# A change to a kernel

A Trainium2 kernel in raw Bass. Each change is traced through the code before it is run; then its result is given, and at the end why.

## The inputs

From the reference program:

~~~python
kernel_name = 'mk_seq_preln_d2_jaxref_r4_ee9c2b'
~~~

The reference program's inputs, by name, type and shape:

~~~text
L0_attn_x: float32 [8, 512, 512]
L0_attn_Wq: float32 [512, 512]
L0_attn_Wk: float32 [512, 512]
L0_attn_Wv: float32 [512, 512]
L0_attn_Wo: float32 [512, 512]
L0_ffn_gate_w: float32 [8, 512]
L0_ffn_w_gate: float32 [8, 256, 512]
L0_ffn_w_up: float32 [8, 256, 512]
L0_ffn_w_down: float32 [8, 512, 256]
L0_ffn_sh_gate: float32 [512, 512]
L0_ffn_sh_up: float32 [512, 512]
L0_ffn_sh_down: float32 [512, 512]
L0_ffn_se_gate_w: float32 [1, 512]
L1_attn_weight_qkv: float32 [1536, 512]
L1_attn_weight_out: float32 [512, 512]
L1_ffn_gate_w: float32 [512, 64]
L1_ffn_bias: float32 [64]
L1_ffn_w_gate: float32 [64, 512, 192]
L1_ffn_w_up: float32 [64, 512, 192]
L1_ffn_w_down: float32 [64, 192, 512]
L1_ffn_ws_gate: float32 [512, 192]
L1_ffn_ws_up: float32 [512, 192]
L1_ffn_ws_down: float32 [192, 512]
~~~

## The kernel

This version passes the check below. Parts that the changes do not touch are left out, as marked.

~~~python
from contextlib import ExitStack
import concourse.bass as bass
from concourse import mybir
F32 = mybir.dt.float32
I32 = mybir.dt.int32
U32 = mybir.dt.uint32
ALU = mybir.AluOpType
ACT = mybir.ActivationFunctionType
AX = mybir.AxisListType
P = 128
C = 512
CC = C // P
TOKENS = 4096
TILES = TOKENS // P
LN_EPS = 1e-5
BATCHES = 8
SEQ = TOKENS // BATCHES
# ... lines 18 to 25 left out
    def __init__(self, eng, sem, base=0):
        self.eng, self.sem, self.base, self.n = eng, sem, base, 0
# ... lines 28 to 32 left out
def constants(nc, ctx, ident, ones):
    set_up = ctx.enter_context(nc.semaphore("constants_set"))
    with nc.Block() as block:
        @block.gpsimd
        def _(pool):
            nc.gpsimd.memset(ident[:], 0.0).then_inc(set_up, 1)
# ... lines 39 to 53 left out
def first_attention(nc, x_dram, wq, wk, wv, wo, X, ident, ones):
    with ExitStack() as ctx:
        sb = lambda name, shape: ctx.enter_context(nc.sbuf_tensor(name, shape, F32))
        sem = lambda name: ctx.enter_context(nc.semaphore(name))
        ps = lambda name, shape: ctx.enter_context(nc.psum_tensor(name, shape, F32))
# ... lines 59 to 63 left out
        eps = sb("a_eps", [P, 1])
        shift = sb("a_shift", [P, 1])
        carrier = sb("a_carrier", [P, 4])
# ... lines 67 to 75 left out
        pj = ps("a_pj", [P, 2, SEQ])
# ... lines 77 to 85 left out
        pj_full = sem("a_pj_full")
        pj_taken = [sem("a_pj_taken0"), sem("a_pj_taken1")]
# ... lines 88 to 108 left out
        def _(pool):
            nc.gpsimd.memset(eps[:], LN_EPS).then_inc(zeroed, 1)
# ... lines 111 to 124 left out
        def _(pe):
            def bank_free(n, b):
                pe.wait_ge(pj_taken[n % 2], b * (T_PER // 2) + ST // 2 + n // 2)
            def transposes(b, first):
                pe.wait_ge(xn_ready, b + 1)
                for c in range(CC):
# ... lines 131 to 133 left out
                    elif c >= 2:
                        pe.wait_ge(pj_taken[c % 2], 1)
                    for i in range(ST):
                        ins = pe.transpose(pj[:, c % 2, P * i:P * (i + 1)], xn[:, i, P * c:P * (c + 1)], ident[:])
                    ins.then_inc(pj_full, 1)
            def project(u, b):
# ... lines 140 to 148 left out
                ins.then_inc(pj_full, 1)
# ... lines 150 to 173 left out
            def outputs(b, u):
                pe.wait_ge(attn_ready, (b + 1) * QUADS)
                for i in range(ST):
# ... lines 177 to 180 left out
                    ins.then_inc(pj_full, 1)
            def batch(b, last):
                for k in range(2):
                    pe.wait_ge(pj_taken[k], b * (T_PER // 2) + 2)
                for u in range(12):
                    project(u, b)
                for k in range(2):
                    pe.wait_ge(pj_taken[k], b * (T_PER // 2) + 8)
# ... lines 189 to 207 left out
        def _(act):
            def root(b):
                act.wait_ge(var_ready, b + 1)
                nc.scalar.activation(std[:], mean_var[:, :, 1], ACT.Sqrt, bias=eps[:]).then_inc(std_ready, 1)
            def take_xnT(b, c, n):
                act.wait_ge(pj_full, n)
                nc.scalar.copy(xnT[:, c, :], pj[:, c % 2, :]).then_inc(pj_taken[c % 2], 1)
            def batch(b, last):
                for u in range(0, 12, 2):
                    kind, j = divmod(u, 4)
                    act.wait_ge(pj_full, b * T_PER + 4 + u + 1)
                    if kind == 0:
                        nc.scalar.mul(qT[:, j, :], pj[:, 0, :], ATTN_SCALE).then_inc(pj_taken[0], 1)
                    elif kind == 1:
                        for r in range(4):
                            ins = nc.scalar.copy(kT[32 * r:32 * r + 32, 4 * j + r, :], pj[32 * r:32 * r + 32, 0, :])
                        ins.then_inc(pj_taken[0], 1)
                    else:
                        nc.scalar.copy(v[:, j, :], pj[:, 0, :]).then_inc(pj_taken[0], 1)
# ... lines 227 to 248 left out
        def _(dve):
# ... lines 250 to 261 left out
            def take_xnT(c, n):
                dve.wait_ge(pj_full, n)
                dve.tensor_copy(xnT[:, c, :], pj[:, 1, :]).then_inc(pj_taken[1], 1)
# ... lines 265 to 274 left out
            def batch(b, last):
                steps = Steps(dve, dve_steps, b * PER_TURN + 2)
                for u in range(1, 12, 2):
                    kind, j = divmod(u, 4)
                    dve.wait_ge(pj_full, b * T_PER + 4 + u + 1)
                    if kind == 0:
                        dve.tensor_scalar(qT[:, j, :], pj[:, 1, :], ATTN_SCALE, None, ALU.mult).then_inc(pj_taken[1], 1)
                    elif kind == 1:
                        for r in range(4):
                            ins = dve.tensor_copy(kT[32 * r:32 * r + 32, 4 * j + r, :], pj[32 * r:32 * r + 32, 1, :])
                        ins.then_inc(pj_taken[1], 1)
                    else:
                        dve.tensor_copy(v[:, j, :], pj[:, 1, :]).then_inc(pj_taken[1], 1)
# ... lines 288 to 294 left out
                for i in range(ST):
                    dve.wait_ge(pj_full, b * T_PER + 4 + (12 if last else 16) + i + 1)
                    xt = X[:, bass.ds(b * ST + i, 1), :].rearrange("p t c -> p (t c)")
                    dve.tensor_tensor(xt, xt, pj[:, i % 2, :], ALU.add).then_inc(pj_taken[i % 2], 1)
# ... lines 299 to 312 left out
GROUP = 4
GROUPS = TILES // GROUP
# ... lines 315 to 318 left out
def tile_row(X, t):
    return X[:, bass.ds(t, 1), :].rearrange("p t c -> p (t c)")
def group_rows(x, g):
    return x.rearrange("(t p) c -> p t c", p=P)[:, GROUP * g:GROUP * (g + 1), :]
def first_ffn_shared(nc, X, ident, ones, before, gate_w, sh_gate, sh_up, sh_down, w_gate, w_up, w13, xs, table,
                     weight_all, slot_all, tile_expert, tile_slot, w_p):
    with ExitStack() as ctx:
        sb = lambda name, shape, dt=F32: ctx.enter_context(nc.sbuf_tensor(name, shape, dt))
        sem = lambda name: ctx.enter_context(nc.semaphore(name))
        ps = lambda name, shape: ctx.enter_context(nc.psum_tensor(name, shape, F32))
        w_g, w_u, w_d = (w_p[:, :, C * j:C * (j + 1)] for j in range(3))
        w_route = sb("b_wroute", [P, CC, E1 + 1])
        eps = sb("b_eps", [P, 1])
        carrier = sb("b_carrier", [P, 8])
        empty = sb("b_empty", [P, SLOTS1 // P], U32)
        zrow = sb("b_zrow", [P, C])
# ... lines 335 to 372 left out
        pj = ps("b_pj", [P, 2, C])
# ... lines 374 to 382 left out
        pj_full = sem("b_pj_full")
        pj_taken = [sem("b_pj_taken0"), sem("b_pj_taken1")]
# ... lines 385 to 399 left out
        def _(sp):
# ... lines 401 to 404 left out
            sp.dma_start(table.rearrange("(p s) one -> p (s one)", p=P), empty[:]).then_inc(rows_zeroed, 16)
            sp.dma_start(xs[TOKENS:ROWS, :], zrow[:]).then_inc(rows_zeroed, 16)
# ... lines 407 to 410 left out
            for g in range(GROUPS):
                sp.wait_ge(xn_ready, g + 1)
                sp.dma_start(group_rows(xs[0:TOKENS, :], g), xn[:]).then_inc(xn_stored, 16)
            sp.wait_ge(xn_stored, 16 * GROUPS)
            sp.wait_ge(rows_zeroed, 32)
        @block.gpsimd
        def _(pool):
            nc.gpsimd.memset(eps[:], LN_EPS).then_inc(set_up, 1)
            nc.gpsimd.memset(total[:], 0.0).then_inc(set_up, 1)
            nc.gpsimd.memset(zrow[:], 0.0).then_inc(set_up, 1)
            nc.gpsimd.iota(empty[:], [[0, SLOTS1 // P]], base=TOKENS, channel_multiplier=0).then_inc(set_up, 1)
# ... lines 422 to 431 left out
            def turn(g):
                pool.wait_ge(slots_ready, g + 1)
                pool.wait_ge(carried, g)
                nc.gpsimd.tensor_tensor(carrier[:, 0:1], eps[:], eps[:], ALU.add).then_inc(carried, 1)
# ... lines 436 to 443 left out
            pool.wait_ge(scattered, 16 * GROUPS * GROUP * TOP1)
        PJ = 8
        @block.tensor
        def _(pe):
            def bank_free(u, g):
                pe.wait_ge(pj_taken[u % 2], g * (PJ // 2) + 2 + u // 2)
            def transposes(g, first):
                pe.wait_ge(xn_ready, g + 1)
                for c in range(CC):
                    if not first:
                        bank_free(c, g - 1)
                    elif c >= 2:
                        pe.wait_ge(pj_taken[c % 2], 1)
                    for i in range(GROUP):
                        ins = pe.transpose(pj[:, c % 2, P * i:P * (i + 1)], xn[:, i, P * c:P * (c + 1)], ident[:])
                    ins.then_inc(pj_full, 1)
            def group(g, last):
                for k in range(2):
                    pe.wait_ge(pj_taken[k], g * (PJ // 2) + 2)
                pe.wait_ge(chosen_ready, g)
                for i in range(GROUP):
                    for c in range(CC):
                        ins = pe.matmul(lg[:, i, :], xnT[:, c, P * i:P * (i + 1)], w_route[:, c, :],
                                        start=(c == 0), stop=(c == CC - 1))
                ins.then_inc(lg_full, 1)
                for f in range(HSC1):
                    pe.wait_ge(h_ready, g * HSC1 + f - 1) if f >= 1 else pe.wait_ge(h_ready, g * HSC1)
                    for k, w in ((0, w_g), (1, w_u)):
                        for c in range(CC):
                            ins = pe.matmul(up[:, 2 * (f % 2) + k, :], w[:, c, P * f:P * (f + 1)], xnT[:, c, :],
                                            start=(c == 0), stop=(c == CC - 1))
                    ins.then_inc(up_full, 1)
                pe.wait_ge(chosen_ready, g + 1)
                pe.wait_ge(slots_ready, g)
                for i in range(GROUP + 1):
                    for j in range(min(i + 1, GROUP)):
                        ins = pe.matmul(cnt[:, i, :], ones[:, P:2 * P] if j == i else ones[:, 0:P], chosen[:, j, :],
                                        start=(j == 0), stop=(j == min(i, GROUP - 1)))
                ins.then_inc(cnt_full, 1)
                if not last:
                    transposes(g + 1, False)
                pe.wait_ge(h_ready, (g + 1) * HSC1)
                for i in range(GROUP):
                    bank_free((0 if last else 4) + i, g)
                    for f in range(HSC1):
                        ins = pe.matmul(pj[:, i % 2, :], hT[:, f, P * i:P * (i + 1)], w_d[:, f, :],
                                        start=(f == 0), stop=(f == HSC1 - 1))
                    ins.then_inc(pj_full, 1)
# ... lines 492 to 498 left out
        def _(act):
            def root(g):
                act.wait_ge(var_ready, g + 1)
                nc.scalar.activation(std[:], mean_var[:, :, 1], ACT.Sqrt, bias=eps[:]).then_inc(std_ready, 1)
            def take_xnT(c, n):
                act.wait_ge(pj_full, n)
                nc.scalar.copy(xnT[:, c, :], pj[:, c % 2, :]).then_inc(pj_taken[c % 2], 1)
            def group(g, last):
                act.wait_ge(gap_ready, g + 1)
                nc.scalar.activation(gates[:], gap[:], ACT.Sigmoid).then_inc(gates_ready, 1)
                if not last:
                    root(g + 1)
                for f in range(HSC1):
                    act.wait_ge(up_full, g * HSC1 + f + 1)
                    act.wait_ge(h_ready, g * HSC1 + f - 1) if f >= 1 else act.wait_ge(h_ready, g * HSC1)
                    nc.scalar.activation(sil[:, f % 2, :], up[:, 2 * (f % 2), :], ACT.Silu).then_inc(sil_ready, 1)
                if not last:
                    for c in (0, 2):
                        take_xnT(c, g * PJ + 4 + c + 1)
# ... lines 518 to 522 left out
            with act.Fori(1, GROUPS - 1) as g:
                group(g, False)
            group(GROUPS - 1, True)
        @block.vector
        def _(dve):
            def normalise(g, steps, first):
                layernorm_tiles(dve, steps, lambda i: tile_row(X, g * GROUP + i), stats, mean_var, GROUP,
                                carrier[:, 4:5], eps[:]).then_inc(var_ready, 1)
# ... lines 531 to 535 left out
                for i in range(GROUP):
                    ins = dve.tensor_scalar(xn[:, i, :], tile_row(X, g * GROUP + i),
                                            mean_var[:, i, 0:1], rstd[:, i:i + 1], ALU.subtract, ALU.mult)
                ins.then_inc(xn_ready, 1)
            def take_xnT(c, n):
                dve.wait_ge(pj_full, n)
                dve.tensor_copy(xnT[:, c, :], pj[:, 1, :]).then_inc(pj_taken[1], 1)
            def choose(g, steps):
# ... lines 544 to 546 left out
                dve.tensor_copy(carrier[:, 5:6], eps[:])
# ... lines 548 to 551 left out
                dve.tensor_copy(carrier[:, 6:7], eps[:])
# ... lines 553 to 567 left out
            def place_slots(g, steps):
                steps.mark(dve.tensor_tensor(base[:], total[:], region[:], ALU.add))
                dve.wait_ge(cnt_full, g + 1)
                steps.wait()
                steps.mark(dve.tensor_tensor(place[:], cnt[:, 0:GROUP, :],
                                             base[:].unsqueeze(1).broadcast_to([P, GROUP, E1]), ALU.add))
                steps.mark(dve.tensor_tensor(total[:], total[:], cnt[:, GROUP, :], ALU.add))
                steps.wait()
                for k in range(TOP1):
                    ins = dve.tensor_tensor(picked[:, :, k, :], onehot[:, :, k, :], place[:], ALU.mult)
                steps.mark(ins)
                steps.wait()
                steps.mark(dve.tensor_reduce(slot_f[:], picked[:], AX.X, ALU.add))
                steps.wait()
                dve.wait_ge(scattered, g * (16 * GROUP * TOP1))
                dve.tensor_copy(token_now[:], token_id[:, bass.ds(g * GROUP, GROUP)])
                dve.tensor_copy(slot_all_f[:, bass.ds(g * GROUP, GROUP), :], slot_f[:])
                dve.tensor_copy(expert_all[:, bass.ds(g * GROUP, GROUP), :], best_f[:])
                dve.tensor_copy(slot_now[:], slot_f[:]).then_inc(slots_ready, 1)
                dve.wait_ge(gates_ready, g + 1)
                steps.mark(dve.tensor_copy(weight_all[:, bass.ds(g * GROUP, GROUP), :], gates[:, :, 0:TOP1]))
            PER_TURN = 13
            def group(g, last):
                steps = Steps(dve, steps_sem, g * PER_TURN + 2)
                choose(g, steps)
                if not last:
                    normalise(g + 1, steps, False)
                for f in range(HSC1):
                    dve.wait_ge(sil_ready, g * HSC1 + f + 1)
                    dve.tensor_tensor(hT[:, f, :], sil[:, f % 2, :], up[:, 2 * (f % 2) + 1, :], ALU.mult)\
                        .then_inc(h_ready, 1)
                place_slots(g, steps)
                assert steps.n == PER_TURN - (2 if last else 0), steps.n
                if not last:
                    for c in (1, 3):
                        take_xnT(c, g * PJ + 4 + c + 1)
                for i in range(GROUP):
                    dve.wait_ge(pj_full, g * PJ + 4 + (0 if last else 4) + i + 1)
                    dve.scalar_tensor_tensor(out=tile_row(X, g * GROUP + i), in0=pj[:, i % 2, :],
                                             scalar=gates[:, i, 2:3], in1=tile_row(X, g * GROUP + i),
                                             op0=ALU.mult, op1=ALU.add).then_inc(pj_taken[i % 2], 1)
                return steps
# ... lines 610 to 613 left out
            group(0, False)
            with dve.Fori(1, GROUPS - 1) as g:
                group(g, False)
            steps = group(GROUPS - 1, True)
# ... lines 618 to 641 left out
            steps.mark(dve.tensor_scalar(past[:], t_expert[:], float(TOKENS // P), None, ALU.mult))
# ... lines 643 to 663 left out
def first_ffn_experts(nc, ident, w13, w13_loaded, w2, w_down, xs, table, ys, tile_expert, tile_slot, w_qkv, w_p,
                      qkv_loaded):
    with ExitStack() as ctx:
        sb = lambda name, shape, dt=F32: ctx.enter_context(nc.sbuf_tensor(name, shape, dt))
        sem = lambda name: ctx.enter_context(nc.semaphore(name))
        ps = lambda name, shape: ctx.enter_context(nc.psum_tensor(name, shape, F32))
        ids = sb("c_ids", [P, 2, 1], U32)
# ... lines 671 to 676 left out
        carrier = sb("c_carrier", [P, 2])
# ... lines 678 to 683 left out
        gathered = [sem("c_gathered0"), sem("c_gathered1")]
# ... lines 685 to 702 left out
                for p in range(2):
                    tile(ii, p, "")
            for p in range(2):
                tile(PAIRS1 - 1, p, "last")
# ... lines 707 to 712 stand in the diff
            sp.dma_start(w_p[:], w_qkv.rearrange("(c p) o -> p c o", p=P)).then_inc(qkv_loaded, 16)
        @block.gpsimd
        def _(pool):
            def load_ids(ii, p, start):
                slot = pool.value_load(tile_slot[0:1, bass.ds(ii * 2 + p, 1)], min_val=0, max_val=SLOTS1 - P)
                if not start:
                    pool.wait_ge(gathered[p], ii * 16)
                pool.dma_start(ids[:, p, :], table[bass.ds(slot, P), :]).then_inc(ids_loaded[p], 16)
            def tile(ii, p, which):
# ... lines 722 to 727 left out
                nc.gpsimd.tensor_tensor(carrier[:, 0:1], ident[:, 0:1], ident[:, 0:1], ALU.add).then_inc(carried, 1)
                nc.gpsimd.indirect_dma_start(xg[:, p, :], None, xs,
                                             bass.IndirectOffsetOnAxis(ap=ids[:, p, :], axis=0)).then_inc(gathered[p], 16)
# ... lines 731 to 733 left out
        def _(pe):
            def turn_x(ii, p, start):
                pe.wait_ge(gathered[p], ii * 16 + 16)
                if not start:
                    pe.wait_ge(xgT_ready, ii * 2 + p - 1)
                for c in range(CC):
                    ins = pe.transpose(xp[:, p, P * c:P * (c + 1)], xg[:, p, P * c:P * (c + 1)], ident[:])
                ins.then_inc(x_turned, 1)
            def load_expert(ii, p):
                return pe.value_load(tile_expert[0:1, bass.ds(ii * 2 + p, 1)], min_val=0, max_val=E1 - 1)
            def turn_h(ii, p, start):
# ... lines 745 to 747 left out
                for f in range(HC1):
                    ins = pe.transpose(hp[:, p, P * f:P * (f + 1)], h[:, p, P * f:P * (f + 1)], ident[:])
                ins.then_inc(h_turned, 1)
            def down(ii, p, start, e):
# ... lines 752 to 754 left out
                for f in range(HC1):
                    ins = pe.matmul(yp[:, p, :], hT[:, p, P * f:P * (f + 1)],
                                    w2[:, bass.ds(e * HC1 + f, 1), :].rearrange("p a c -> p (a c)"),
                                    start=(f == 0), stop=(f == HC1 - 1))
                ins.then_inc(y_full, 1)
            def tile(ii, p, which):
# ... lines 761 to 768 left out
                for c in range(CC):
                    ins = pe.matmul(up[:, p, :], xgT[:, p, P * c:P * (c + 1)],
                                    w13[:, bass.ds(e * CC + c, 1), :].rearrange("p a f -> p (a f)"),
# ... lines 772 to 787 left out
        def _(act):
            def take_x(ii, p, start):
# ... lines 790 to 792 left out
                nc.scalar.copy(xgT[:, p, :], xp[:, p, :]).then_inc(xgT_ready, 1)
            def store(ii, p):
                act.wait_ge(y_ready, ii * 2 + p + 1)
                act.dma_start(ys[bass.ds(ii * (2 * P) + p * P, P), :], y[:, p, :]).then_inc(stored[p], 16)
# ... lines 797 to 843 left out
def second_attention(nc, X, ident, ones, ys, slot_all, weight_all, w_out, w_p, qkv_loaded):
    with ExitStack() as ctx:
        sb = lambda name, shape, dt=F32: ctx.enter_context(nc.sbuf_tensor(name, shape, dt))
        sem = lambda name: ctx.enter_context(nc.semaphore(name))
        ps = lambda name, shape: ctx.enter_context(nc.psum_tensor(name, shape, F32))
        w_o = sb("d_wo", [P, CC, C])
        minus_half = sb("d_minus_half", [P, 1])
        carrier = sb("d_carrier", [P, 4])
# ... lines 852 to 874 left out
        gathered = [sem("d_gathered0"), sem("d_gathered1")]
# ... lines 876 to 902 left out
        def _(pool):
            nc.gpsimd.memset(minus_half[:], -0.5).then_inc(set_up, 1)
            pool.wait_ge(set_up, 1)
            def gather(m, l, slots):
# ... lines 907 to 910 left out
                nc.gpsimd.tensor_tensor(carrier[:, 0:1], minus_half[:], minus_half[:], ALU.add).then_inc(carried, 1)
                for t in range(TOP1):
                    nc.gpsimd.indirect_dma_start(y[:, t, :], None, ys, bass.IndirectOffsetOnAxis(
                        ap=slot_now[:, l, t:t + 1], axis=0)).then_inc(gathered[l % 2], 16)
# ... lines 915 to 977 left out
        def _(act):
            def take_x(n, l):
                act.wait_ge(x_turned, n + 1)
                nc.scalar.copy(xnT[:, l % 2, :], xp[:]).then_inc(xnT_ready, 1)
            def take_qkv(n, l, j, side, start):
# ... lines 983 to 987 left out
                else:
                    nc.scalar.copy(tile_row((k, v)[j - 1], side * POS + l), qkv_p[:, j, :]).then_inc(qkv_ready, 1)
# ... lines 990 to 992 left out
            def take_a(n, l):
                act.wait_ge(a_turned, n + 1)
                nc.scalar.copy(aoT[:, l % 2, :], ap[:]).then_inc(aoT_ready, 1)
# ... lines 996 to 1016 left out
        def _(dve):
            def tile(ch, l):
                return tile_row(X, ch + l // POS + (l % POS) * CHUNKS)
            def carry(column):
                dve.tensor_copy(carrier[:, column:column + 1], minus_half[:])
            def slots(ch, first):
                by_chunk = slot_all[:].rearrange("p (l ch) t -> p l ch t", ch=CHUNKS)
                if not first:
                    for p in range(2):
                        dve.wait_ge(gathered[p], ch * (16 * TOP1 * POS // 2))
                    carry(1)
                dve.tensor_copy(slot_now[:], by_chunk[:, :, bass.ds(ch, 1), :].rearrange("p l c t -> p l (c t)"))\
                    .then_inc(slots_ready, 1)
            def combine(ch, l, steps):
                m = ch * POS + l
                x = tile(ch, l)
                dve.wait_ge(gathered[l % 2], (ch * (POS // 2) + l // 2 + 1) * (16 * TOP1))
                for t in range(TOP1):
                    weight = weight_all[:, bass.ds(ch + l * CHUNKS, 1), t:t + 1].rearrange("p a b -> p (a b)")
# ... lines 1036 to 1062 left out
            def scores(n, l, side, start, steps):
# ... lines 1064 to 1067 left out
                steps.mark(dve.tensor_tensor(prod[:, 0:m, :], k[:, bass.ds(side * POS, m), :],
                                             q[:, l % Q_RING:l % Q_RING + 1, :].broadcast_to([P, m, C]), ALU.mult))
                steps.wait()
                steps.mark(dve.tensor_reduce(s[:, 0:m, :], prod[:, 0:m, :].rearrange("p m (h d) -> p m h d", h=HEADS),
                                             AX.X, ALU.add))
                steps.wait()
                steps.mark(dve.tensor_reduce(most[:], s[:, 0:m, :].rearrange("p m h -> p h m"), AX.X, ALU.max))
# ... lines 1075 to 1077 left out
            def average(n, l, side, steps):
                m = l + 1
                dve.wait_ge(e_ready, n + 1)
                steps.mark(dve.tensor_reduce(most[:], e[:, 0:m, :].rearrange("p m h -> p h m"), AX.X, ALU.add))
# ... lines 1082 to 1088 left out
                vs = v[:, bass.ds(side * POS, m), :].rearrange("p m (h d) -> p m h d", h=HEADS)
# ... lines 1090 to 1092 left out
                dve.tensor_reduce(ao[:, l % Q_RING, :], prod[:, 0:m, :].rearrange("p m c -> p c m"), AX.X, ALU.add)\
# ... lines 1094 to 1132 left out
CAP = 2 * (512 * TOP2 // E2)
SLOTS2 = E2 * CAP
ROWS2 = TOKENS + CAP
XC = C + E2
FAR = 3.0e38
NO_SLOT = 1.0e6
RING = 4
# ... lines 1140 to 1146 stand in the diff
        ps = lambda name, shape: ctx.enter_context(nc.psum_tensor(name, shape, F32))
        w_g = sb("e_wg", [P, CC, H2])
        w_u = sb("e_wu", [P, CC, H2])
        w_d = sb("e_wd", [P, 2, C])
        w_route = sb("e_wroute", [P, CC, E2])
        bias_all = sb("e_bias", [P, E2])
        eps = sb("e_eps", [P, 1])
        carrier = sb("e_carrier", [P, 12])
        empty = sb("e_empty", [E2, CAP], U32)
        zrow = sb("e_zrow", [CAP, XC])
        set_iota = sb("e_set_iota", [P, SETS])
        expert_iota = sb("e_expert_iota", [P, E2])
        region = sb("e_region", [P, E2])
        token_id = sb("e_token_id", [P, TILES])
        stats = sb("e_stats", [P, GROUP, 6])
# ... lines 1162 to 1167 stand in the diff
        hT = sb("e_hT", [P, 2, GROUP * P])
        sil = sb("e_sil", [P, 2, GROUP * P])
        score = sb("e_score", [P, GROUP, E2])
        biased = sb("e_biased", [P, GROUP, E2])
# ... lines 1172 to 1194 left out
        pj = ps("e_pj", [P, 2, C])
# ... lines 1196 to 1199 left out
        rows_set = sem("e_rows_set")
# ... lines 1201 to 1205 left out
        x_final = sem("e_x_final")
        x_stored = sem("e_x_stored")
        pj_full = sem("e_pj_full")
        pj_taken = [sem("e_pj_taken0"), sem("e_pj_taken1")]
        lg_full = sem("e_lg_full")
        score_ready = sem("e_score_ready")
        chosen_ready = sem("e_chosen_ready")
        weight_ready = sem("e_weight_ready")
# ... lines 1214 to 1219 left out
        steps_sem = sem("e_steps")
# ... lines 1221 to 1225 left out
        def _(sp):
            sp.dma_start(w_route[:], gate_w.rearrange("(c p) e -> p c e", p=P)).then_inc(w_loaded, 16)
            sp.dma_start(bias_all[:], bias.unsqueeze(0).broadcast_to([P, E2])).then_inc(w_loaded, 16)
            for dst, src in ((w_g, ws_gate), (w_u, ws_up)):
                sp.dma_start(dst[:], src.rearrange("(c p) o -> p c o", p=P)).then_inc(w_loaded, 16)
            for f in range(2):
                sp.dma_start(w_d[0:HP[f], f, :], ws_down[P * f:P * f + HP[f], :]).then_inc(w_loaded, 16)
# ... lines 1233 to 1239 stand in the diff
                    sp.dma_start(dst, src[e].rearrange("(p c) f -> p c f", c=n)).then_inc(ring_loaded[e], 16)
            for g in range(GROUPS):
                sp.wait_ge(xn_ready, g + 1)
                sp.dma_start(group_rows(xs[0:TOKENS, 0:C], g), xn[:]).then_inc(xn_stored, 16)
# ... lines 1244 to 1255 stand in the diff
                out, pattern, base=base, channel_multiplier=m,
                allow_small_or_imprecise_dtypes=True).then_inc(set_up, 1)
            nc.gpsimd.memset(eps[:], LN_EPS).then_inc(set_up, 1)
            nc.gpsimd.memset(total[:], 0.0).then_inc(set_up, 1)
            nc.gpsimd.memset(zrow[:], 0.0).then_inc(set_up, 1)
            iota(empty[:], [[1, CAP]], TOKENS, 0)
            iota(set_iota[:], [[1, SETS]], 0, 0)
            iota(expert_iota[:], [[1, E2]], 0, 0)
# ... lines 1264 to 1270 stand in the diff
                pool.wait_ge(carried, g)
                nc.gpsimd.tensor_tensor(carrier[:, 0:1], eps[:], eps[:], ALU.add).then_inc(carried, 1)
                for i in range(GROUP):
                    for k in range(TOP2):
                        nc.gpsimd.indirect_dma_start(
                            table, bass.IndirectOffsetOnAxis(ap=slot_now[:, i, k:k + 1], axis=0),
                            token_now[:, i:i + 1], None, bounds_check=SLOTS2 - 1, oob_is_err=False)\
                            .then_inc(scattered, 16)
            turn(0)
            with pool.Fori(1, GROUPS) as g:
                turn(g)
            pool.wait_ge(scattered, 16 * GROUPS * GROUP * TOP2)
        PJ = 8
        @block.tensor
        def _(pe):
            def bank_free(u, g):
                pe.wait_ge(pj_taken[u % 2], g * (PJ // 2) + 2 + u // 2)
            def transposes(g, first):
                pe.wait_ge(xn_ready, g + 1)
                for c in range(CC):
                    if not first:
                        bank_free(c, g - 1)
                    elif c >= 2:
                        pe.wait_ge(pj_taken[c % 2], 1)
                    for i in range(GROUP):
                        ins = pe.transpose(pj[:, c % 2, P * i:P * (i + 1)], xn[:, i, P * c:P * (c + 1)], ident[:])
                    ins.then_inc(pj_full, 1)
            def group(g, last):
                for k in range(2):
                    pe.wait_ge(pj_taken[k], g * (PJ // 2) + 2)
                for i in range(GROUP):
                    for c in range(CC):
                        ins = pe.matmul(lg[:, i, :], xnT[:, c, P * i:P * (i + 1)], w_route[:, c, :],
                                        start=(c == 0), stop=(c == CC - 1))
                ins.then_inc(lg_full, 1)
                for f in range(2):
                    pe.wait_ge(h_ready, g * 2)
                    for k, w in ((0, w_g), (1, w_u)):
                        for c in range(CC):
                            ins = pe.matmul(up[0:HP[f], f, k, :], w[:, c, P * f:P * f + HP[f]], xnT[:, c, :],
                                            start=(c == 0), stop=(c == CC - 1))
                    ins.then_inc(up_full, 1)
                if not last:
                    transposes(g + 1, False)
                pe.wait_ge(h_ready, g * 2 + 2)
                for i in range(GROUP):
                    bank_free((0 if last else 4) + i, g)
                    for f in range(2):
                        ins = pe.matmul(pj[:, i % 2, :], hT[0:HP[f], f, P * i:P * (i + 1)], w_d[0:HP[f], f, :],
                                        start=(f == 0), stop=(f == 1))
                    ins.then_inc(pj_full, 1)
                pe.wait_ge(chosen_ready, g + 1)
                pe.wait_ge(slots_ready, g)
                for i in range(GROUP + 1):
                    for j in range(min(i + 1, GROUP)):
                        ins = pe.matmul(cnt[:, i, :], ones[:, P:2 * P] if j == i else ones[:, 0:P], chosen[:, j, :],
                                        start=(j == 0), stop=(j == min(i, GROUP - 1)))
                ins.then_inc(cnt_full, 1)
            pe.wait_ge(w_loaded, 96)
            transposes(0, True)
            group(0, False)
            with pe.Fori(1, GROUPS - 1) as g:
                group(g, False)
            group(GROUPS - 1, True)
        @block.scalar
        def _(act):
            def root(g):
                act.wait_ge(var_ready, g + 1)
                nc.scalar.activation(std[:], mean_var[:, :, 1], ACT.Sqrt, bias=eps[:]).then_inc(std_ready, 1)
# ... lines 1340 to 1346 stand in the diff
                nc.scalar.activation(score[:], lg[:], ACT.Sigmoid).then_inc(score_ready, 1)
                for f in range(2):
                    act.wait_ge(up_full, g * 2 + f + 1)
                    nc.scalar.activation(sil[0:HP[f], f, :], up[0:HP[f], f, 0, :], ACT.Silu).then_inc(sil_ready, 1)
# ... lines 1351 to 1364 stand in the diff
            def carry(column):
                dve.tensor_copy(carrier[:, column:column + 1], eps[:])
            def statistics(g, steps):
                layernorm_tiles(dve, steps, lambda i: tile_row(X, g * GROUP + i), stats, mean_var, GROUP,
                                carrier[:, 4:5], eps[:]).then_inc(var_ready, 1)
            def normalise(g, steps, first):
# ... lines 1371 to 1375 left out
                for i in range(GROUP):
                    ins = dve.tensor_scalar(xn[:, i, :], tile_row(X, g * GROUP + i),
                                            mean_var[:, i, 0:1], rstd[:, i:i + 1], ALU.subtract, ALU.mult)
                ins.then_inc(xn_ready, 1)
            def take_xnT(c, n):
                dve.wait_ge(pj_full, n)
                dve.tensor_copy(xnT[:, c, :], pj[:, 1, :]).then_inc(pj_taken[1], 1)
# ... lines 1383 to 1387 left out
            def choose_sets(g, steps):
# ... lines 1389 to 1415 left out
                steps.mark(dve.tensor_reduce(set_kept[:], set_onehot[:].rearrange("p i k s -> p i s k"), AX.X, ALU.add))
# ... lines 1417 to 1424 left out
            def choose(g, steps):
# ... lines 1426 to 1441 left out
                dve.tensor_reduce(chosen[:], onehot[:].rearrange("p i k e -> p i e k"), AX.X, ALU.add)\
# ... lines 1443 to 1446 left out
                steps.mark(dve.tensor_reduce(weight_sum[:], weight[:], AX.X, ALU.add))
# ... lines 1448 to 1451 left out
                dve.scalar_tensor_tensor(out=weight_rows[:], in0=weight[:], scalar=ROUTE_SCALE,
                                         in1=weight_sum[:].unsqueeze(2).broadcast_to(G3), op0=ALU.mult, op1=ALU.mult)\
                    .then_inc(weight_ready, 1)
            def place_slots(g, steps):
                dve.wait_ge(cnt_full, g + 1)
                steps.mark(dve.tensor_tensor(place[:], cnt[:, 0:GROUP, :], total[:].unsqueeze(1).broadcast_to(G3),
                                             ALU.add))
                steps.wait()
                steps.mark(dve.tensor_tensor(total[:], total[:], cnt[:, GROUP, :], ALU.add))
                steps.mark(dve.scalar_tensor_tensor(out=fits[:], in0=place[:], scalar=float(CAP), in1=chosen[:],
                                                    op0=ALU.is_lt, op1=ALU.mult))
                steps.wait()
                steps.mark(dve.tensor_tensor(place[:], place[:], region[:].unsqueeze(1).broadcast_to(G3), ALU.add))
                steps.wait()
                steps.mark(dve.tensor_tensor(place[:], place[:], fits[:], ALU.mult))
                steps.wait()
                carry(10)
                for i in range(GROUP):
                    ins = dve.max(slot_top[:, i, :], place[:, i, :])
                steps.mark(ins)
                steps.wait()
                steps.mark(dve.tensor_scalar(slot_none[:], slot_top[:], 0.0, NO_SLOT, ALU.is_equal, ALU.mult))
                steps.wait()
                steps.mark(dve.scalar_tensor_tensor(out=slot_top[:], in0=slot_top[:], scalar=1.0, in1=slot_none[:],
                                                    op0=ALU.subtract, op1=ALU.add))
                steps.wait()
                dve.wait_ge(scattered, g * (16 * GROUP * TOP2))
                dve.tensor_scalar(token_now[:], token_id[:, bass.ds(g * GROUP, GROUP)], 0.0, None, ALU.add)
                dve.tensor_copy(slot_now[:], slot_top[:]).then_inc(slots_ready, 1)
            PER_TURN = 1 + 1 + 10 + 1 + 7 + 8
            def group(g, last):
                steps = Steps(dve, steps_sem, g * PER_TURN + 2)
                if not last:
                    statistics(g + 1, steps)
                    normalise(g + 1, steps, False)
                choose_sets(g, steps)
                hidden(g)
                if not last:
# ... lines 1490 to 1503 stand in the diff
            steps = Steps(dve, steps_sem)
            statistics(0, steps)
            normalise(0, steps, True)
            for c in (1, 3):
                take_xnT(c, c + 1)
            group(0, False)
# ... lines 1510 to 1517 stand in the diff
        ps = lambda name, shape: ctx.enter_context(nc.psum_tensor(name, shape, F32))
        ids_rows = sb("f_ids_rows", [E2, CAP], U32)
        ids_rows_f = sb("f_ids_rows_f", [E2, CAP])
        ids_f = sb("f_ids_f", [CAP, E2])
        ids = sb("f_ids", [CAP, ROWS_RING, 1], U32)
# ... lines 1523 to 1527 left out
        y = sb("f_y", [CAP, RING, C])
        carrier = sb("f_carrier", [P, 2])
# ... lines 1530 to 1538 left out
        gathered = [sem(f"f_gathered{r}") for r in range(ROWS_RING)]
        added = sem("f_added")
# ... lines 1541 to 1543 left out
        sil_ready = sem("f_sil_ready")
        h_ready = sem("f_h_ready")
        h_turned = sem("f_h_turned")
        hT_ready = sem("f_hT_ready")
# ... lines 1548 to 1554 stand in the diff
                expert(r, r, 0, "first")
            with eng.Fori(1, TURNS - 1) as t:
                for r in range(ROWS_RING):
                    expert(t * ROWS_RING + r, r, t, "")
# ... lines 1559 to 1562 left out
        def _(sp):
            sp.dma_start(ids_rows[:], table.rearrange("(e s) one -> e (s one)", e=E2)).then_inc(ids_loaded, 16)
        @block.gpsimd
        def _(pool):
            def gather(e, r, n):
                pool.wait_ge(ids_ready, e + 1)
                pool.wait_ge(carried, n)
                nc.gpsimd.tensor_tensor(carrier[:, 0:1], ident[:, 0:1], ident[:, 0:1], ALU.add).then_inc(carried, 1)
                nc.gpsimd.indirect_dma_start(xg[:, r, :], None, xs, bass.IndirectOffsetOnAxis(
                    ap=ids[:, r, :], axis=0)).then_inc(gathered[r], 16)
            def add(e, r, n):
                pool.wait_ge(y_ready, e + 1)
# ... lines 1575 to 1582 stand in the diff
                    add(e, r, e * 2 + AHEAD + 1)
                else:
                    add(e, r, E2 + e)
            for e in range(AHEAD):
# ... lines 1587 to 1597 stand in the diff
                pe.wait_ge(gathered[r], t * 16 + 16)
                if not start:
                    pe.wait_ge(xgT_ready, e - 1)
                rows = xg[:, r, 0:C].rearrange("s (p c) -> s c p", c=CC)
                for c in range(CC):
                    ins = pe.transpose(xp[:, r % 2, CAP * c:CAP * (c + 1)], rows[:, c, :], ident[0:CAP, 0:CAP])
                ins.then_inc(x_turned, 1)
            def turn_h(e, r, start):
# ... lines 1606 to 1609 left out
                for f in range(2):
                    ins = pe.transpose(hp[:, r % 2, CAP * f:CAP * (f + 1)], halves[:, f, :], ident[0:CAP, 0:CAP])
                ins.then_inc(h_turned, 1)
            def down(e, r, start):
# ... lines 1614 to 1616 left out
                for f in range(2):
                    ins = pe.matmul(yp[:, r % 2, :], hT[:, r % 2, CAP * f:CAP * (f + 1)], wd_ring[:, r % RING, f, :],
                                    start=(f == 0), stop=(f == 1))
                ins.then_inc(y_full, 1)
            def expert(e, r, t, which):
                first = which == "first" and r == 0
                pe.wait_ge(ring_loaded[r % RING], (t * 2 + r // RING) * 48 + 48)
# ... lines 1624 to 1626 left out
                for k, w in ((0, wg_ring), (1, wu_ring)):
                    for c in range(CC):
                        ins = pe.matmul(up[:, r % 2, H2 * k:H2 * (k + 1)], xgT[:, r % 2, CAP * c:CAP * (c + 1)],
                                        w[:, r % RING, c, :], start=(c == 0), stop=(c == CC - 1))
# ... lines 1631 to 1638 left out
            pe.transpose(hp[:, 0, 0:E2], ids_rows_f[:], ident[0:E2, 0:E2]).then_inc(ids_turned, 1)
# ... lines 1640 to 1644 left out
        def _(act):
            def load(e, r):
                act.wait_ge(y_full, e - (RING - 1))
                for dst, src, n in ((wg_ring[:, r, :, :], w_gate, CC), (wu_ring[:, r, :, :], w_up, CC),
                                    (wd_ring[:, r, :, :], w_down, 2)):
                    act.dma_start(dst, src[bass.ds(e, 1)].rearrange("a (p c) f -> p (a c) f", c=n))\
                        .then_inc(ring_loaded[r], 16)
            def take_x(e, r, start):
# ... lines 1653 to 1655 left out
                nc.scalar.copy(xgT[:, r % 2, :], xp[:, r % 2, 0:CC * CAP]).then_inc(xgT_ready, 1)
            def expert(e, r, t, which):
# ... lines 1658 to 1663 left out
                if not (which == "first" and r < 2) and not (which == "last" and r >= ROWS_RING - RING + 2):
                    load(e + RING - 2, (r - 2) % RING)
# ... lines 1666 to 1668 left out
        def _(dve):
            def pick_ids(e, r, start):
                if not start:
                    dve.wait_ge(added, (e - ROWS_RING + 1) * 16)
                dve.tensor_scalar(ids[:, r, :], ids_f[:, bass.ds(e, 1)], 0.0, None, ALU.add).then_inc(ids_ready, 1)
# ... lines 1674 to 1678 left out
            def take_y(e, r, start):
                dve.wait_ge(y_full, e + 1)
                if not start:
                    dve.wait_ge(added, (e - RING + 1) * 16)
                weight = xg[:, r, bass.ds(e + C, 1)]
                dve.tensor_scalar(y[:, r % RING, :], yp[:, r % 2, :], weight, None, ALU.mult).then_inc(y_ready, 1)
            def expert(e, r, t, which):
# ... lines 1686 to 1693 left out
                if not first:
                    take_y(e - 1, (r - 1) % ROWS_RING, which == "first" and r <= RING)
# ... lines 1696 to 1707 left out
def program(nc, x, wq, wk, wv, wo, route1, w_gate1, w_up1, w_down1, sh_gate, sh_up, sh_down, w_qkv, w_out,
            route2, bias2, w_gate2, w_up2, w_down2, ws_gate, ws_up, ws_down, out):
    rows_1 = nc.dram_tensor("rows_1", [ROWS, C], F32).ap()
    table_1 = nc.dram_tensor("table_1", [SLOTS1, 1], U32).ap()
# ... lines 1712 to 1718 stand in the diff
        constants(nc, ctx, ident, ones)
        with ExitStack() as rows_ctx:
            X = rows_ctx.enter_context(nc.sbuf_tensor("X", [P, TILES, C], F32))
            first_attention(nc, x, wq, wk, wv, wo, X, ident, ones)
            with ExitStack() as routed:
# ... lines 1724 to 1728 left out
                with ExitStack() as weights:
# ... lines 1730 to 1734 left out
                    first_ffn_shared(nc, X, ident, ones, w13_loaded, route1, sh_gate, sh_up, sh_down, w_gate1, w_up1,
                                     w13, rows_1, table_1, weight_all, slot_all, tile_expert, tile_slot, w_p)
                    w2 = sb("w2", [P, HC1 * E1, C])
                    first_ffn_experts(nc, ident, w13, w13_loaded, w2, w_down1, rows_1, table_1, expert_rows,
                                      tile_expert, tile_slot, w_qkv, w_p, qkv_loaded)
                second_attention(nc, X, ident, ones, expert_rows, slot_all, weight_all, w_out, w_p, qkv_loaded)
            wg_ring = rows_ctx.enter_context(nc.sbuf_tensor("wg_ring", [P, RING, CC, H2], F32))
            wu_ring = rows_ctx.enter_context(nc.sbuf_tensor("wu_ring", [P, RING, CC, H2], F32))
# ... lines 1743 to 1751 stand in the diff
    from concourse import mybir as _mybir
    from concourse.bass_utils import run_bass_kernel_spmd as _run
    a = {name: _np.asarray(value) for name, value in inputs.items()}
    turned = lambda w: _np.swapaxes(w, -1, -2)
    laid_out = {
        "x": a["L0_attn_x"].reshape(TOKENS, C),
        "wq": turned(a["L0_attn_Wq"]), "wk": turned(a["L0_attn_Wk"]), "wv": turned(a["L0_attn_Wv"]),
        "wo": turned(a["L0_attn_Wo"]),
        "route1": turned(_np.concatenate([a["L0_ffn_gate_w"], a["L0_ffn_se_gate_w"]], axis=0)),
# ... lines 1761 to 1770 left out
    for name, value in laid_out.items():
        value = _np.ascontiguousarray(value)
        arrays[f"in_{name}_dram"] = value
        args.append(nc.dram_tensor(f"in_{name}_dram", value.shape, _mybir.dt.from_np(value.dtype),
                                   kind="ExternalInput").ap())
    out = nc.dram_tensor("out_dram", (TOKENS, C), F32, kind="ExternalOutput").ap()
# ... lines 1777 to 1779 left out
~~~

## The check

Each version is built for the chip and then run in the instruction-level simulator with its race detector on. The run must end, and the outputs must be finite and agree with the reference within bounds. A version can fail by a data race, a semaphore race, a deadlock, NaN or inf, wrong values, a read of memory that it has not written, or a refusal by the build. The simulator fills memory that was never written with NaN and refuses most reads of bytes that still belong to an earlier tile.

## Change 1, to the kernel above

~~~diff
--- before.py
+++ after.py
@@ -707,6 +707,8 @@
         block = ctx.enter_context(nc.Block())
         @block.sync
         def _(sp):
+            for p in range(2):
+                sp.wait_ge(gathered[p], 16)
             for e in range(E1):
                 sp.dma_start(w2[:, HC1 * e:HC1 * (e + 1), :],
                              w_down[e].rearrange("(c p) o -> p c o", p=P)).then_inc(w2_loaded, 16)
@@ -1140,7 +1142,7 @@
 ROWS_RING = 2 * RING
 AHEAD = 4
 def second_ffn_shared(nc, X, ident, ones, gate_w, bias, ws_gate, ws_up, ws_down, w_gate, w_up, w_down,
-                      wg_ring, wu_ring, wd_ring, ring_loaded, xs, table, total_rows):
+                      wg_ring, wu_ring, wd_ring, ring_loaded, xs, table, out):
     with ExitStack() as ctx:
         sb = lambda name, shape, dt=F32: ctx.enter_context(nc.sbuf_tensor(name, shape, dt))
         sem = lambda name: ctx.enter_context(nc.semaphore(name))
@@ -1162,6 +1164,7 @@
         mean_var = sb("e_mean_var", [P, GROUP, 2])
         std = sb("e_std", [P, GROUP])
         rstd = sb("e_rstd", [P, GROUP])
+        y = sb("e_y", [P, GROUP, C])
         xn = sb("e_xn", [P, GROUP, C])
         weight_rows = sb("e_weight_rows", [P, GROUP, E2])
         xnT = sb("e_xnT", [P, CC, GROUP * P])
@@ -1233,7 +1236,6 @@
             sp.wait_ge(set_up, SET_UP)
             sp.dma_start(table.rearrange("(e s) one -> e (s one)", e=E2), empty[:]).then_inc(rows_set, 16)
             sp.dma_start(xs[TOKENS:ROWS2, :], zrow[:]).then_inc(rows_set, 16)
-            sp.dma_start(total_rows[TOKENS:ROWS2, :], zrow[:, 0:C]).then_inc(rows_set, 16)
             for e in range(RING):
                 for dst, src, n in ((wg_ring[:, e, :, :], w_gate, CC), (wu_ring[:, e, :, :], w_up, CC),
                                     (wd_ring[:, e, :, :], w_down, 2)):
@@ -1244,12 +1246,12 @@
                 sp.wait_ge(weight_ready, g + 1)
                 sp.dma_start(group_rows(xs[0:TOKENS, C:XC], g), weight_rows[:]).then_inc(weight_stored, 16)
                 sp.wait_ge(x_final, g + 1)
-                sp.dma_start(group_rows(total_rows[0:TOKENS, :], g), X[:, GROUP * g:GROUP * (g + 1), :])\
+                sp.dma_start(group_rows(out, g), X[:, GROUP * g:GROUP * (g + 1), :])\
                     .then_inc(x_stored, 16)
             sp.wait_ge(xn_stored, 16 * GROUPS)
             sp.wait_ge(weight_stored, 16 * GROUPS)
             sp.wait_ge(x_stored, 16 * GROUPS)
-            sp.wait_ge(rows_set, 48)
+            sp.wait_ge(rows_set, 32)
         @block.gpsimd
         def _(pool):
             iota = lambda out, pattern, base, m: nc.gpsimd.iota(
@@ -1264,7 +1266,7 @@
             iota(region[:], [[CAP, E2]], 1, 0)
             iota(token_id[:], [[P, TILES]], 0, 1)
             nc.gpsimd.memset(carrier[:], 0.0).then_inc(set_up, 1)
-            pool.wait_ge(rows_set, 48)
+            pool.wait_ge(rows_set, 32)
             pool.wait_ge(set_up, SET_UP)
             def turn(g):
                 pool.wait_ge(slots_ready, g + 1)
@@ -1340,7 +1342,7 @@
             def take_xnT(c, n):
                 act.wait_ge(pj_full, n)
                 nc.scalar.copy(xnT[:, c, :], pj[:, c % 2, :]).then_inc(pj_taken[c % 2], 1)
-            def group(g, last):
+            def group(g, start, last):
                 if not last:
                     root(g + 1)
                 act.wait_ge(lg_full, g + 1)
@@ -1351,14 +1353,19 @@
                 if not last:
                     for c in (0, 2):
                         take_xnT(c, g * PJ + 4 + c + 1)
+                if not start:
+                    act.wait_ge(x_final, g)
+                for i in range(GROUP):
+                    act.wait_ge(pj_full, g * PJ + 4 + (0 if last else 4) + i + 1)
+                    nc.scalar.copy(y[:, i, :], pj[:, i % 2, :]).then_inc(pj_taken[i % 2], 1)
             act.wait_ge(set_up, SET_UP)
             root(0)
             for c in (0, 2):
                 take_xnT(c, c + 1)
-            group(0, False)
+            group(0, True, False)
             with act.Fori(1, GROUPS - 1) as g:
-                group(g, False)
-            group(GROUPS - 1, True)
+                group(g, False, False)
+            group(GROUPS - 1, False, True)
         @block.vector
         def _(dve):
             G3 = [P, GROUP, E2]
@@ -1490,14 +1497,11 @@
                     for c in (1, 3):
                         take_xnT(c, g * PJ + 4 + c + 1)
                 choose(g, steps)
-                for i in range(GROUP):
-                    dve.wait_ge(pj_full, g * PJ + 4 + (0 if last else 4) + i + 1)
-                    x = tile_row(X, g * GROUP + i)
-                    dve.tensor_tensor(x, x, pj[:, i % 2, :], ALU.add).then_inc(pj_taken[i % 2], 1)
+                place_slots(g, steps)
                 for k in range(2):
                     dve.wait_ge(pj_taken[k], g * (PJ // 2) + (4 if last else 6))
-                dve.tensor_copy(carrier[:, 3:4], eps[:]).then_inc(x_final, 1)
-                place_slots(g, steps)
+                x = X[:, bass.ds(g * GROUP, GROUP), :]
+                dve.tensor_tensor(x, x, y[:], ALU.add).then_inc(x_final, 1)
                 assert steps.n == PER_TURN - (2 if last else 0), steps.n
             dve.wait_ge(set_up, SET_UP)
             dve.wait_ge(w_loaded, 96)
@@ -1510,8 +1514,7 @@
             with dve.Fori(1, GROUPS - 1) as g:
                 group(g, False)
             group(GROUPS - 1, True)
-def second_ffn_experts(nc, ident, w_gate, w_up, w_down, wg_ring, wu_ring, wd_ring, ring_loaded, xs, table, total_rows,
-                       out):
+def second_ffn_experts(nc, ident, w_gate, w_up, w_down, wg_ring, wu_ring, wd_ring, ring_loaded, xs, table, out):
     with ExitStack() as ctx:
         sb = lambda name, shape, dt=F32: ctx.enter_context(nc.sbuf_tensor(name, shape, dt))
         sem = lambda name: ctx.enter_context(nc.semaphore(name))
@@ -1548,7 +1551,6 @@
         y_full = sem("f_y_full")
         y_ready = sem("f_y_ready")
         carried = sem("f_carried")
-        copied = sem("f_copied")
         TURNS = E2 // ROWS_RING
         def turns(eng, expert):
             for r in range(ROWS_RING):
@@ -1575,8 +1577,9 @@
                 pool.wait_ge(added, e * 16)
                 pool.wait_ge(carried, n)
                 nc.gpsimd.tensor_tensor(carrier[:, 0:1], ident[:, 0:1], ident[:, 0:1], ALU.add).then_inc(carried, 1)
-                nc.gpsimd.indirect_dma_start(total_rows, bass.IndirectOffsetOnAxis(ap=ids[:, r, :], axis=0),
-                                             y[:, r % RING, :], None, compute_op=ALU.add).then_inc(added, 16)
+                nc.gpsimd.indirect_dma_start(out, bass.IndirectOffsetOnAxis(ap=ids[:, r, :], axis=0),
+                                             y[:, r % RING, :], None, bounds_check=TOKENS - 1, oob_is_err=False,
+                                             compute_op=ALU.add).then_inc(added, 16)
             def expert(e, r, t, which):
                 if not (which == "last" and r >= ROWS_RING - AHEAD):
                     gather(e + AHEAD, (r + AHEAD) % ROWS_RING, e * 2 + AHEAD)
@@ -1587,11 +1590,6 @@
                 gather(e, e, e)
             turns(pool, expert)
             pool.wait_ge(added, 16 * E2)
-            rows = TOKENS // 8
-            for b in range(8):
-                pool.dma_start(out[rows * b:rows * (b + 1), :], total_rows[rows * b:rows * (b + 1), :])\
-                    .then_inc(copied, 16)
-            pool.wait_ge(copied, 16 * 8)
         @block.tensor
         def _(pe):
             def turn_x(e, r, t, start):
@@ -1712,7 +1710,6 @@
     expert_rows = nc.dram_tensor("expert_rows", [2 * PAIRS1 * P, C], F32).ap()
     rows_2 = nc.dram_tensor("rows_2", [ROWS2, XC], F32).ap()
     table_2 = nc.dram_tensor("table_2", [SLOTS2, 1], U32).ap()
-    total_rows = nc.dram_tensor("total_rows", [ROWS2, C], F32).ap()
     with ExitStack() as ctx:
         ident = ctx.enter_context(nc.sbuf_tensor("ident", [P, P], F32))
         ones = ctx.enter_context(nc.sbuf_tensor("ones", [P, 2 * P], F32))
@@ -1743,9 +1740,9 @@
             wd_ring = rows_ctx.enter_context(nc.sbuf_tensor("wd_ring", [HH2, RING, 2, C], F32))
             ring_loaded = [rows_ctx.enter_context(nc.semaphore(f"ring_loaded{r}")) for r in range(RING)]
             second_ffn_shared(nc, X, ident, ones, route2, bias2, ws_gate, ws_up, ws_down, w_gate2, w_up2, w_down2,
-                              wg_ring, wu_ring, wd_ring, ring_loaded, rows_2, table_2, total_rows)
+                              wg_ring, wu_ring, wd_ring, ring_loaded, rows_2, table_2, out)
             second_ffn_experts(nc, ident, w_gate2, w_up2, w_down2, wg_ring, wu_ring, wd_ring, ring_loaded, rows_2,
-                               table_2, total_rows, out)
+                               table_2, out)
 def kernel(**inputs):
     import numpy as _np
     import concourse.bacc as _bacc
~~~

### Trace

1. The hunks, in order.
- `first_ffn_experts`, sync: two waits, `gathered[0]` and `gathered[1]` at 16, before the `w2` loads.
- `second_ffn_shared` takes `out` for `total_rows`. New SBUF `e_y`, `[P, GROUP, C]`, 8192 bytes per partition.
- Sync: the zero fill of `total_rows` goes, `rows_set` drops from 48 to 32, and X is stored to `out`.
- Pool: the `rows_set` wait becomes 32.
- Scalar `group(g, start, last)`: new wait on `x_final`, four copies of `pj` into `y`, which increment `pj_taken[i % 2]`.
- Vector `group`: the four PSUM adds and the carrier copy go, `place_slots` moves ahead of the `pj_taken` waits, and one add of `y` into X increments `x_final`.
- `second_ffn_experts`: accumulate into `out` with `bounds_check=TOKENS - 1`; the final copy and `copied` go.
- `program`: `total_rows` goes.

2. Can the new sync waits hang? Pool's `load_ids(ii, p, ...)` waits `gathered[p]` at `ii * 16`, so the second gather on p follows the first, and 16 means exactly the first one landed. The gather takes `xg`, `ids` and `xs`, none of them `w2`. Lines 722 to 727 are left out, but the printed instructions of the first gathers need nothing from the `w2` load. No cycle appears.

3. `rows_set`: two DMAs remain, `table` and `xs[TOKENS:ROWS2, :]`, giving 2 × 16 = 32. Both waits say 32. The count agrees.

4. Is `out` written before it is accumulated into? Sync stores 16 groups of 512 rows, 16 × 4 × 128 = 4096 rows, and waits `x_stored` at 256 before the block ends. The expert accumulates come in a later function. `add` waits `added` at `e * 16`, so accumulates do not overlap, as the Trainium skill's DMA page demands of accumulating DMAs on the same bytes.
Padding ids: `iota(empty[:], [[1, CAP]], TOKENS, 0)` gives 4096 and up. With `bounds_check=4095, oob_is_err=False` these rows are skipped, the form the table scatter already uses. The removed copy carried only its own `copied` wait; `added` at `16 * E2` still ends the pool stream.

5. `pj_taken` counts. After `transposes(0)` each bank holds 2. In group 0, `transposes(1)` asks for 2 and 3 per bank and the takes bring it to 4. The outputs call `bank_free(4 + i, 0)`: 4, 4, 5, 5. Scalar's copies bring each bank to 6. Vector waits `0 * 4 + 6`.
Middle, g = 7: start 30, takes 32, outputs 34 = 28 + 6.
Last, g = 15: start 62, outputs 64 = 60 + 4.
Scalar's `pj_full` waits at g = 0 are 9 to 12, and at g = 15 are 125 to 128, matching 4 + 15 × 8 + 4 = 128.
Bank 1 now gets increments from Vector (c = 1, 3) and Scalar (i = 1, 3); tensor's `bank_free` separates them. The counts hold.

6. `y` reuse. Scalar at g waits `x_final >= g`, which Vector gives on the add of g − 1, the reader of `y`. Vector reads `y` after both banks have counted all four copies. In group 0 no wait is needed. `x_final` sits on the add itself, so the sync store of X follows the finished add.
Operands: a PSUM source and a 4-byte SBUF output on ScalarE; both inputs of the add in SBUF from partition 0, shape `[128, 4, 512]`. Legal.

7. Deadlock from moving `place_slots`? It waits `cnt_full` g + 1; tensor issues those counts after the outputs. The outputs need Scalar's copies, which need `x_final >= g` from Vector's previous turn. Tensor also needs `chosen_ready` g + 1, given in `choose` just before. No cycle. `steps.n` loses no marked instruction, since the removed ones were unmarked.

8. Which waits went with the removed Vector adds? They incremented `pj_taken` after `choose(g)` in Vector's order. Tensor's `group(g + 1)` opens with `pj_taken[k] >= (g + 1) * 4 + 2`, which formerly meant that `choose(g)` had been passed. Now Scalar alone makes the last two increments of that count per bank, so each buffer this edge guarded needs a new look.
`hT`: Vector waits for the outputs of g, which read `hT`, before its next turn. Closed by `dve.wait_ge(pj_taken[k], ...)`.
`sil`: Scalar's output waits follow tensor's `h_ready` wait, hence Vector's reads of `sil`. Closed.
`chosen`: rewritten after `cnt_full` in `place_slots`. Closed.

9. `score`: written by Scalar in `nc.scalar.activation(score[:], lg[:], ACT.Sigmoid)` after `lg_full >= g + 1` only. Who reads it last? `choose` issues the `chosen` reduce, then reaches `weight_sum` from `weight`, shape `[P, GROUP, E2]`. Lines 1443 to 1446 are left out, among them the one that makes `weight`; a routing weight normalised to a sum comes from the sigmoid score masked by `chosen`, and so reads `score` after `chosen` is done.

10. Is that read ordered before `score` of the next group? For g + 1 from 1 to 14, Scalar runs `root(g + 2)` first, whose `var_ready >= g + 3` comes from Vector's `statistics(g + 2)`, after group g. Vector's stream puts the read earlier and its steps waits completed it. Ordered.
For g + 1 = 15, `if not last: root(g + 1)` is skipped. Scalar ends group 14 with `x_final >= 14` (Vector's group 13) and the four copies, then waits `lg_full >= 16`.
Tensor reaches that after `chosen_ready >= 15`, `slots_ready >= 14` (Vector's `place_slots(13)`), the counts, and `pj_taken >= 62`, which Scalar's copies and Vector's takes before `choose(14)` satisfy.
The latest Vector event in this chain is the `chosen` reduce of 14. The weight multiply of 14 comes after it and signals nothing that tensor or Scalar waits on before `score` of 15 is written.
In the old code Vector's adds, behind `choose(14)`, made the `pj_taken` edge. Nothing printed replaces it: a write after read on `score`, unordered.

11. Space: `e_y` adds 8 KiB per partition beside X (64 KiB), the rings and other buffers. `H2` and several declarations are left out, so no total can be formed.

12. Weighing: sync gating, bounds, counts, `y` reuse and the moved `place_slots` hold. The remaining fault is the last turn's `score` overwrite against Vector's weight read for group 14, unordered on every schedule as far as happens-before goes. The read rests on inference from lines left out, which leaves some doubt. A data race is the forecast.

Verdict before the run: it fails with a data race (chance of passing: 24 in 100).

### Result

The version failed with a data race.

~~~text
RaceCondition: Single-core race (core 0)
WRITE(e_score) without proper synchronization with prior op READ(e_score) which is DVE instruction #2352, but this WRITE is only synchronized with DVE instructions through #2351.
Prior Instruction I-9039 : DVE TensorTensor wait:S[e_chosen_ready]>=R[DVE_tmp_8850] out=[dt.float32@e_weight_set:[[256, 128], [1, 256]]] in=[dt.float32@e_chosen_set:[[256, 128], [1, 256]], dt.float32@e_score_set:[[256, 128], [1, 256]]] op=AluOpType.mult  update:S[e_steps]++1
Current Instruction I-8665 : ACT Activation wait:S[e_lg_full]>=8 out=[dt.float32@e_score_set:[[256, 128], [1, 256]]] in=[dt.float32@e_lg_set:[[256, 128], [1, 256]], 0, 1, 0] func=ActivationFunctionType.Sigmoid  update:S[e_score_ready]++1
~~~

## Trying a fix

Step 10 found this, though `GROUPS` is 8: its 14 and 15 are 6 and 7, hence `e_lg_full>=8`. DVE #2352 is group 6's `e_chosen` times `e_score` multiply; the Sigmoid is ordered only through #2351. Scalar needs `weight_ready >= g`, signalled behind that read.

~~~diff
--- before.py
+++ after.py
@@ -1347,4 +1347,5 @@
                     root(g + 1)
                 act.wait_ge(lg_full, g + 1)
+                act.wait_ge(weight_ready, g)
                 nc.scalar.activation(score[:], lg[:], ACT.Sigmoid).then_inc(score_ready, 1)
                 for f in range(2):
~~~

At g = 7 the wait needs seven `weight_ready` increments, the last from `choose(6)`, which likely waits for the multiply before the final weight operation. Vector gives it before needing score 7, so no cycle appears, and the eighth increment follows that score. At g = 0 the wait is for 0. No space or count changes. The main doubt is a second fault later, in the bounded accumulates into `out`, which the stopped run may not have reached. Chance of passing: 84 in 100.

The patched version passed the check.

The patched version passed and was not run on a chip. The wait cures the race: group 6's weights must be finished before group 7's scores are written. That `weight_ready` lies behind the read rests in part on left-out lines. In groups 1 to 6, `root(g + 1)` already gave that order, so the wait adds none there. The pass also answers the doubt about the accumulates into `out`.

## Why change 1 failed

The Trainium skill's architecture page gives the rule: engines are ordered only through semaphores, and unsynchronised access to the same memory is a real hazard. In the original kernel, the adds `dve.tensor_tensor(x, x, pj[:, i % 2, :], ALU.add).then_inc(pj_taken[i % 2], 1)` followed `choose`, so `pj_taken` covered the read. On a chip, group 7's scores could enter group 6's weights, depending on timing (not run).

The trace in hindsight. Steps 8 to 10 decided it. GROUPS is 8, not 16, which makes these false. Step 4: "16 × 4 × 128 = 4096" is 8192; 8 × 4 × 128 = 4096, and `x_stored` is waited at 128, not "256". Step 5: "Middle, g = 7" is the last turn: start 30, no takes, outputs 32; "g = 15" does not exist, and the last `pj_full` waits are 61 to 64, not "125 to 128". Step 10: "For g + 1 = 15" is 7, so `lg_full` 8, `chosen_ready` 7, `slots_ready` 6, `pj_taken` 30, `x_final` 6; "1 to 14" is 1 to 6.

Step 9 inferred the read from left-out lines; the message settles it.

To carry over. When another engine takes over increments such as `pj_taken`, list every buffer whose reuse the old incrementing engine's program order covered, and check the last, peeled turn separately, where `if not last:` drops further waits.
